# A change to a kernel

A Trainium2 kernel in raw Bass. Each change is traced through the code before it is run; then its result is given, and at the end why.

## The inputs

From the reference program:

~~~python
kernel_name = 'mk_xattn_ffn_d2_seqx_r8_d4d31c'
~~~

The reference program's inputs, by name, type and shape:

~~~text
x: float32 [16, 128, 128]
ctx_1024: float32 [16, 128, 128]
L0_xattn_Wq: float32 [128, 8]
L0_xattn_bq: float32 [8]
L0_xattn_Wout: float32 [128, 128]
L0_xattn_bout: float32 [128]
L0_ffn_fc1_A: float32 [32, 128, 64]
L0_ffn_fc1_B: float32 [32, 64, 512]
L0_ffn_fc2_A: float32 [32, 512, 64]
L0_ffn_fc2_B: float32 [32, 64, 128]
L0_ffn_fc1_logits: float32 [32]
L0_ffn_fc2_logits: float32 [32]
L1_xattn_Wq: float32 [128, 128]
L1_xattn_bq: float32 [128]
L1_xattn_Wk: float32 [128, 128]
L1_xattn_bk: float32 [128]
L1_xattn_Wv: float32 [128, 128]
L1_xattn_bv: float32 [128]
L1_xattn_Wo: float32 [128, 128]
L1_xattn_bo: float32 [128]
L1_ffn_w_r1: float32 [128, 32]
L1_ffn_b_r1: float32 [32]
L1_ffn_w_r2: float32 [32, 8]
L1_ffn_b_r2: float32 [8]
L1_ffn_w_h1: float32 [128, 32]
L1_ffn_b_h1: float32 [32]
L1_ffn_w_h2: float32 [32, 1]
L1_ffn_b_h2: float32 [1]
L1_ffn_expert_w1: float32 [8, 256, 64]
L1_ffn_expert_b1: float32 [8, 64]
L1_ffn_expert_w2: float32 [8, 64, 384]
L1_ffn_expert_b2: float32 [8, 384]
L1_ffn_w_s1: float32 [256, 64]
L1_ffn_b_s1: float32 [64]
L1_ffn_w_s2: float32 [64, 384]
L1_ffn_b_s2: float32 [384]
L1_ffn_shared_weight: float32 []
L1_ffn_w_f1: float32 [128, 256]
L1_ffn_b_f1: float32 [256]
L1_ffn_w_f2: float32 [256, 128]
L1_ffn_b_f2: float32 [128]
L1_ffn_integration_weight: float32 [128]
L1_ffn_mu: float32 [128]
~~~

## The kernel

This version passes the check below. Parts that the changes do not touch are left out, as marked.

~~~python
import numpy as np
import concourse.bass as bass
from concourse import mybir
from contextlib import ExitStack
B, S, D = 16, 128, 128
T = B * S
CH = 512
NCH = T // CH
BPC = CH // S
DH, HEADS = 8, 16
NF = S // 2 + 1
TOPK = int(2 * np.log(256))
PRIM, RANK, FF = 32, 64, 512
KC = PRIM * RANK // 128
FT = FF // 128
E, H, HT = 8, 64, 4
ITER = 2
EPS = 1e-5
NEG = -3.0e38
ORDER = (0, 7, 1, 2, 3, 4, 5, 6)
TILES = ((0, None), (1, 0), (1, 1), (2, 0), (2, 1), (3, 0), (3, 1))
NT = len(TILES)
PACK_A = [("wv", 128, D), ("wq8", 128, DH), ("bq8", 128, DH), ("log1", 128, PRIM), ("log2", 128, PRIM),
# ... lines 24 to 26 left out
VK = D + DH
VB = CH // VK
VG = -(-B // VB)
PACK_B = [("ew1", 128, 2 * E * H), ("ws1", 128, 4 * H), ("wq", 128, D), ("bq", 128, 1),
# ... lines 31 to 35 left out
PACK_C = [("ew2", 128, HT * 3 * D), ("ws2", 128, 3 * D), ("eb2", 128, 3 * D), ("bs2", 128, 3 * D)]
def columns(layout):
    at, out = 0, {}
    for name, rows, cols in layout:
        out[name] = (rows, at, cols)
        at += cols
    return out, at
def build(nc, d_xtok, d_xT, d_ctxT, d_packA, d_packB, d_packC, d_a1, d_b1, d_a2, d_b2, d_out):
    F, BF, U32 = mybir.dt.float32, mybir.dt.bfloat16, mybir.dt.uint32
    FR = mybir.dt.float32r
    ALU, ACT, AX = mybir.AluOpType, mybir.ActivationFunctionType, mybir.AxisListType
# ... lines 47 to 49 left out
    SCALE = 1.0 / float(np.sqrt(np.float32(D)))
    ctx = ExitStack()
    with ctx:
        def sb(name, shape, dt=F):
            return ctx.enter_context(nc.sbuf_tensor(name, shape, dt))
        sems = {}
        def sem(name):
            if name not in sems:
                sems[name] = ctx.enter_context(nc.semaphore(name))
            return sems[name]
# ... lines 60 to 73 left out
        PIECE = KC * 128
        ring_at = nc.sbuf_base
        ring = sb("ring", [128, 5 * PIECE])
        def b1_piece(i):
            return ring[:, i * PIECE:(i + 1) * PIECE].rearrange("p (k n) -> p k n", n=FF)
        def a2_piece(f):
            at = (f + 4) % 5
            return ring[:, at * PIECE:(at + 1) * PIECE].rearrange("p (k n) -> p k n", k=KC)
        KP = PIECE // FF
        def A(name, a=0, b=None):
            r, at, n = colA[name]
            return pA[0:r, at + a:at + (n if b is None else b)]
        def W(name, a=0, b=None):
            r, at, n = colB[name]
            return pB[0:r, at + a:at + (n if b is None else b)]
        ps = ctx.enter_context(nc.psum_tensor("ps", [128, 8 * CH], F))
        bank = [ps[:, i * CH:(i + 1) * CH] for i in range(8)]
# ... lines 91 to 140 left out
        xi = sb("xi", [128, T])
# ... lines 142 to 145 left out
        rt = sb("rt", [128, 7, B])
# ... lines 147 to 152 left out
        def C(name):
            r, at, n = colC[name]
            return ring[0:r, PC0 + at:PC0 + at + n]
        idx = ring[:, IDX0:IDX0 + T].bitcast(BF).rearrange("p (c a n) -> p c a n", c=NCH, a=2)
        m72 = xtok_f[:, 0:T // 2].bitcast(BF)
        cb = hB_f[:, :].rearrange("p (c a n) -> p c a n", c=NCH, a=2)
        onesb = sb("onesb", [128, CH], BF)
        bp_e = sb("bp_e", [128, 3 * D], BF)
        bp_s = sb("bp_s", [128, 3 * D], BF)
        piece = xtok_f[:, 0:9 * D].bitcast(BF).rearrange("p (q n) -> p q n", q=3)
        brem = ctxT[:, 2 * CH:2 * CH + 6 * D]
        iwh = sb("iwh", [128, 1])
        bh2h = sb("bh2h", [128, 1])
        half_col = sb("half_col", [128, 1])
        vT = a1_f
        hid_f = sb("hid", [128, HT * CH])
        hid = hid_f[:, :].rearrange("p (f n) -> p f n", f=HT)
        hs = wz[:, 2 * CH:3 * CH]
        hsh = sb("hsh", [128, 2, CH], FR)
        hm = (wz[:, 0:2 * CH].rearrange("p (k n) -> p k n", k=2),
              ring[:, IDX0 + T:IDX0 + T + 2 * CH].rearrange("p (k n) -> p k n", k=2))
        hm_even = sb("hm_even", [128, 2, NT, CH], FR)
# ... lines 175 to 180 left out
        def placed(name, cols, at):
            return nc.alloc_sbuf_tensor_at(name, [128, cols], FR, offset=at)[:, :]
        w1x_hi = placed("w1x_hi", W1C, b2_at)
        w1x_lo = placed("w1x_lo", W1C, pB_at + 4 * colB["ew1"][1])
        x_hi, x_lo = (placed(n, CH, xtok_at + 4 * (2 + i) * CH) for i, n in enumerate(("x_hi", "x_lo")))
        v_hi, v_lo = placed("v_hi", CH, b2_at + 4 * W1C), placed("v_lo", CH, pA_at)
        bg = kv[:, 0:6 * CH].rearrange("p (a k n) -> p a k n", a=2, k=3)
        ne = kv[:, 6 * CH:7 * CH]
        th = kv[:, 7 * CH:8 * CH]
# ... lines 190 to 193 left out
        rr = ctxT[:, 3 * CH:4 * CH]
        res = xT
        def ck(c):
            return slice(c * CH, (c + 1) * CH)
        ident = A("ident")
        block = ctx.enter_context(nc.Block())
        def hid_bank(s, j):
            return bank[(1, 0, 5, 0, 5)[j] if s == 0 else (6, 7)[j % 2]]
        def vk_bank(g):
            return bank[2 + g % 2][:, 0:VB * VK].rearrange("p (b n) -> p b n", b=VB)
        STEPS = ITER * NCH
        ALPHA, BETA, GATE = 0, 1, 2
        def parts(s):
            return (BETA, GATE) if s < NCH else (BETA, ALPHA, GATE)
        def group(s, i):
            return 2 * s + i if s < NCH else 2 * NCH + 3 * (s - NCH) + i
        def group_of(s, part):
            return group(s, parts(s).index(part))
        def owner(n):
            s = next(r for r in range(STEPS) if n < group(r, len(parts(r))))
            return s, parts(s)[n - group(s, 0)]
        LAST = group(STEPS - 1, 2)
        def group_ps(n):
            return ps[:, (n % 2) * 3 * CH:(n % 2 + 1) * 3 * CH].rearrange("p (k n) -> p k n", k=3)
        def masked(s):
            return hm_odd if s % 2 else hm_even
        SLOTS = NCH + 2
        LN = {("ffn", 0): 0, ("ffn", 1): 1}
# ... lines 222 to 226 left out
        def _(sp):
# ... lines 228 to 243 left out
            for c in range(NCH):
                sp.wait_ge(sem("res"), c + 1)
                sp.dma_start(d_out[:, ck(c)], res[:, ck(c)]).then_inc(sem("out"), 16)
            sp.wait_ge(sem("out"), 16 * NCH)
        @block.gpsimd
# ... lines 249 to 268 left out
        def _(act):
# ... lines 270 to 274 left out
            act.activation(cw[:, :, :], bank[1][0:NF, 0:2 * D].rearrange("p (a d) -> p a d", a=2),
                           ACT.Copy).then_inc(sem("cw"), 1)
            act.wait_ge(sem("wvo_ps"), 1)
            act.activation(A("wv"), bank[6][:, 0:D], ACT.Copy).then_inc(sem("wvo"), 1)
            for g in range(VG):
                b0, nb = g * VB, min(VB, B - g * VB)
# ... lines 281 to 288 left out
            act.wait_ge(sem("negmax"), 1)
            act.activation(ecor[:, 0, :], cor[:, 0, :], ACT.Exp, bias=red[:, 6:7]).then_inc(sem("ecor"), 1)
            act.wait_ge(sem("w1_ps"), 1)
            act.activation(w1[:, :], bank[6][:, :], ACT.Copy).then_inc(sem("w1"), 1)
            act.wait_ge(sem("y_ps"), 1)
            act.activation(yb[:, :], bank[4][:, 0:128], ACT.Identity, bias=A("bout")).then_inc(sem("yb"), 1)
            def ln_evac(which, c, dst):
                act.wait_ge(sem("zt_ps"), LN[which, c] + 1)
                act.activation(dst, bank[6][:, :], ACT.Copy).then_inc(sem("z"), 1)
            def z_ffn(c):
                if c >= 2:
                    act.wait_ge(sem("fh_ps"), FT * (c - 1))
                ln_evac("ffn", c, zT[:, c % 2, :])
            def z_att(c):
                if c >= 1:
                    act.wait_ge(sem("q_ps"), c)
                ln_evac("att", c, z3[:, :])
            def gelus(c, tiles):
                for f in tiles:
                    act.wait_ge(sem("fh_ps"), FT * c + f + 1)
                    if c >= 2:
                        act.wait_ge(sem("fo_ps"), c - 1)
                    act.activation(hB[:, c % 2, f, :], bank[2 + f % 2][:, :], ACT.Gelu_apprx_tanh)\
                        .then_inc(sem("fh"), 1)
            def q_evac(c):
                act.wait_ge(sem("q_ps"), c + 1)
                if c == 0:
                    act.wait_ge(sem("bqs"), 1)
                if c >= 2:
                    act.wait_ge(sem("s_ps"), c - 1)
                act.activation(qT[:, c % 2, :], bank[5][:, :], ACT.Identity, bias=bqs[:, 0:1], scale=SCALE)\
                    .then_inc(sem("q"), 1)
            def exps(c):
                act.wait_ge(sem("nmax"), c + 1)
                if c >= 2:
                    act.wait_ge(sem("pn"), c - 1)
                for j in range(BPC):
                    act.activation(prob[:, c % 2, j, :], bank[7][:, j * S:(j + 1) * S], ACT.Exp,
                                   bias=nmax[:, c % 2, j:j + 1], accum_out=psum_[:, c % 2, j:j + 1])\
                        .then_inc(sem("prob"), 1)
            def r1_gelu(c):
                act.wait_ge(sem("r1_ps"), c + 1)
                if c >= 2:
                    act.wait_ge(sem("lg_ps"), c - 1)
                act.activation(r1[0:32, c % 2, :], bank[4][0:32, :], ACT.Gelu, bias=W("br1"))\
                    .then_inc(sem("r1"), 1)
            def second_exp(c, n=1):
                act.wait_ge(sem("dl"), c + n)
                t = slice(c * BPC, (c + n) * BPC)
                act.activation(rt[:, 6, t], rt[:, 4, t], ACT.Exp).then_inc(sem("de"), 1)
            def expand_evac(c, ba, bb):
                if c == 0:
                    act.wait_ge(sem("bp"), 2)
                    act.wait_ge(sem("ew2_lo"), 2)
                for k in range(2):
                    act.wait_ge(sem("idx_ps"), 2 * c + k + 1)
                    act.activation(idx[:, c, k, :], bank[(ba, bb)[k]][:, :], ACT.Copy)\
                        .then_inc(sem("idx"), 1)
            def weights_evac(c, ba, bb):
                for k in range(2):
                    act.wait_ge(sem("c_ps"), 2 * c + k + 1)
                    act.activation(cb[:, c, k, :], bank[(ba, bb)[k]][:, :], ACT.Copy).then_inc(sem("cb"), 1)
            def hidden_gelus(s, tiles=range(HT + 1)):
                for j in tiles:
                    act.wait_ge(sem("hid_ps"), 5 * s + j + 1)
                    if j == HT:
                        if s >= 1:
                            act.wait_ge(sem("hsl"), s)
                        act.activation(hs, hid_bank(s, HT), ACT.Gelu, bias=W("bs1")).then_inc(sem("hs"), 1)
                    else:
                        if s >= 1:
                            act.wait_ge(sem("hm") if j else sem("hlo"), HT * (s - 1) + j + 1)
                        act.activation(hid[:, j, :], hid_bank(s, j), ACT.Gelu,
                                       bias=W("eb1", j, j + 1)).then_inc(sem("hid"), 1)
            z_ffn(0)
            gelus(0, (0, 1))
            act.wait_ge(sem("w2_ps"), 1)
            act.activation(w2[:, :, :], bank[7][:, :].rearrange("p (a d) -> p a d", a=FT), ACT.Copy)\
                .then_inc(sem("w2"), 1)
            gelus(0, (2, 3))
            z_ffn(1)
            for t in range(SLOTS):
# ... lines 371 to 392 left out
                if t == 0:
                    act.wait_ge(sem("in_C"), 16)
                    act.activation(ew2_hi[:, :], C("ew2"), ACT.Copy).then_inc(sem("ew2_hi"), 1)
                    act.activation(ws2_hi[:, :], C("ws2"), ACT.Copy).then_inc(sem("ew2_hi"), 1)
                if t == 1:
                    act.wait_ge(sem("in_B"), 16)
                    act.activation(swc[:, 0:1], W("sw"), ACT.Exp, scale=-1.0).then_inc(sem("swe"), 1)
                    act.activation(w1x_hi, pB[:, colB["ew1"][1]:colB["ew1"][1] + W1C], ACT.Copy)\
                        .then_inc(sem("w1x_hi"), 1)
# ... lines 402 to 404 left out
                    expand_evac(t - 3, 2, 3)
                if q:
                    ln_evac("rt", t - 2, xi[:, ck(t - 2)])
                if q:
                    r1_gelu(t - 2)
                if x and t < SLOTS - 1:
                    weights_evac(t - 3, 2, 3)
                if t == SLOTS - 2:
                    hidden_gelus(0, (0, 1))
            def refine1(s):
                for j in range(2):
                    act.wait_ge(sem("f1_ps"), 2 * s + j + 1)
                    if s >= 1:
                        act.wait_ge(sem("f2_ps"), s)
                    act.activation(fh[:, j, :], bank[7 - j], ACT.Gelu, bias=W("bf1", j, j + 1))\
                        .then_inc(sem("fhg"), 1)
            def halt1(s):
                act.wait_ge(sem("h1_ps"), s + 1)
                if s >= 1:
                    act.wait_ge(sem("h2_ps"), s)
                act.activation(h1, bank[7][0:32, :], ACT.Gelu, bias=W("bh1")).then_inc(sem("h1"), 1)
            def refine2(s):
                act.wait_ge(sem("h2_ps"), s + 1)
                if s >= 1:
                    act.wait_ge(sem("rr"), 2 * s)
                act.activation(th, bank[6], ACT.Tanh, bias=bh2h[:, 0:1], scale=0.5)\
                    .then_inc(sem("th"), 1)
            def squashed(s, part):
                n = group_of(s, part)
                act.wait_ge(sem("part_ps"), n + 1)
                if s >= 1:
                    act.wait_ge(sem("xn"), s)
                if part == BETA:
                    act.activation(bg[:, 0], group_ps(n), ACT.Softplus).then_inc(sem("squash"), 1)
                else:
                    out = al if part == ALPHA else bg[:, 1]
                    act.activation(out, group_ps(n), ACT.Tanh, scale=0.5).then_inc(sem("squash"), 1)
            def last_gate():
                n = group_of(STEPS - 1, GATE)
                for k in range(3):
                    act.wait_ge(sem("stream_ps"), k + 1)
                    act.activation(bg[:, 1, k], group_ps(n)[:, k, :], ACT.Tanh, scale=0.5)\
                        .then_inc(sem("stream"), 1)
            for s in range(STEPS):
                if s + 1 < STEPS:
                    hidden_gelus(s + 1)
                if s == 0:
                    second_exp(NCH - 2, 2)
                if s == 1:
                    weights_evac(NCH - 1, 7, 6)
                if s >= 2:
                    refine2(s - 2)
                squashed(s, BETA)
                if s >= 1:
                    refine1(s - 1)
                if s == 0:
                    expand_evac(NCH - 1, 7, 6)
                    weights_evac(NCH - 2, 7, 6)
                squashed(s, parts(s)[1])
                if s >= 1:
                    halt1(s - 1)
                if NCH <= s < STEPS - 1:
# ... lines 467 to 473 left out
        def _(dve):
            chain = [0]
            def link(ins):
                chain[0] += 1
                ins.then_inc(sem("dve_chain"), 1)
                dve.wait_ge(sem("dve_chain"), chain[0])
# ... lines 480 to 581 left out
            def ln_stats(which, c):
                n = LN[which, c]
                t = bank[n % 2]
                dve.wait_ge(sem("tok_ps"), n + 1)
                for j in range(BPC):
                    dve.bn_stats(lst[:, n % 2, j, :], t[:, j * D:(j + 1) * D]).then_inc(sem("lst"), 1)
                for j in range(BPC):
                    dve.wait_ge(sem("lst"), BPC * n + j + 1)
                    dve.bn_aggr(lmv[:, n % 2, j, :], lst[:, n % 2, j, :]).then_inc(sem("lmv"), 1)
                dve.wait_ge(sem("lmv"), BPC * (n + 1))
                dve.tensor_scalar(lve[:, n % 2, :], lmv[:, n % 2, :, 1], EPS, None, ALU.add)\
                    .then_inc(sem("lve"), 1)
            def ln_scale(which, c):
                n = LN[which, c]
                t = bank[n % 2]
                dve.wait_ge(sem("lrs"), n + 1)
                if n >= 2:
                    dve.wait_ge(sem("zt_ps"), n - 1)
                for j in range(BPC):
                    dve.tensor_scalar(ztok[:, n % 2, j, :], t[:, j * D:(j + 1) * D], lmv[:, n % 2, j, 0:1],
                                      lrs[:, n % 2, j:j + 1], ALU.subtract, ALU.mult)\
                        .then_inc(sem("ztok"), 1)
            def ffn_add(c):
                dve.wait_ge(sem("fo_ps"), c + 1)
                dve.tensor_tensor(xT[:, ck(c)], bank[4][:, :], xT[:, ck(c)], ALU.add)\
                    .then_inc(sem("x2"), 1)
            def att_max(c):
                dve.wait_ge(sem("s_ps"), c + 1)
                dve.tensor_reduce(nmax[:, c % 2, :], bank[7][:, :].rearrange("p (b k) -> p b k", b=BPC),
                                  AX.X, ALU.max, negate=True).then_inc(sem("nmax"), 1)
            def att_norm(c):
                dve.wait_ge(sem("prob"), BPC * (c + 1))
                link(dve.reciprocal(prec[:, c % 2, :], psum_[:, c % 2, :]))
                if c >= 2:
                    dve.wait_ge(sem("pt_ps"), c - 1)
                dve.tensor_tensor(pn[:, c % 2], prob[:, c % 2],
                                  prec[:, c % 2, :].unsqueeze(2).to_broadcast([128, BPC, S]), ALU.mult)\
                    .then_inc(sem("pn"), 1)
            def att_pt(c):
                dve.wait_ge(sem("pt_ps"), c + 1)
                if c >= 2:
                    dve.wait_ge(sem("o_ps"), c - 1)
                dve.tensor_copy(pT[:, c % 2], bank[5][:, :].rearrange("p (b k) -> p b k", b=BPC))\
                    .then_inc(sem("pT"), 1)
            def att_add(c):
                dve.wait_ge(sem("o_ps"), c + 1)
                dve.scalar_tensor_tensor(xT[:, ck(c)], bank[7][:, :], bvo[:, 0:1], xT[:, ck(c)],
                                         ALU.add, ALU.add).then_inc(sem("x3"), 1)
            def route(c):
                t = slice(c * BPC, (c + 1) * BPC)
                iota = W("iota").unsqueeze(1).to_broadcast([128, BPC, E])
                def spread(i):
                    return rt[:, i, t].unsqueeze(2).to_broadcast([128, BPC, E])
                dve.wait_ge(sem("lg_ps"), c + 1)
                dve.tensor_copy(lg[:, t, :], bank[4][:, 0:BPC * E].rearrange("p (b e) -> p b e", b=BPC))\
                    .then_inc(sem("lg"), 1)
                dve.wait_ge(sem("lg"), c + 1)
                link(dve.tensor_reduce(rt[:, 0, t], lg[:, t, :], AX.X, ALU.max))
                link(dve.tensor_tensor(eq[:, :, :], lg[:, t, :], spread(0), ALU.is_equal))
                link(dve.tensor_tensor(eq[:, :, :], eq[:, :, :], iota, ALU.mult))
                link(dve.tensor_reduce(rt[:, 1, t], eq[:, :, :], AX.X, ALU.min))
                link(dve.tensor_tensor(eq[:, :, :], iota, spread(1), ALU.is_equal))
                link(dve.scalar_tensor_tensor(lg[:, t, :], eq[:, :, :], NEG, lg[:, t, :], ALU.mult, ALU.add))
                link(dve.tensor_reduce(rt[:, 2, t], lg[:, t, :], AX.X, ALU.max))
                dve.tensor_tensor(rt[:, 4, t], rt[:, 2, t], rt[:, 0, t], ALU.subtract).then_inc(sem("dl"), 1)
                link(dve.tensor_tensor(eq[:, :, :], lg[:, t, :], spread(2), ALU.is_equal))
                link(dve.tensor_tensor(eq[:, :, :], eq[:, :, :], iota, ALU.mult))
                link(dve.tensor_reduce(rt[:, 3, t], eq[:, :, :], AX.X, ALU.min))
                dve.tensor_tensor(tif[:, t, 0], rt[:, 1, t], rt[:, 3, t], ALU.min).then_inc(sem("tif"), 1)
                dve.tensor_tensor(tif[:, t, 1], rt[:, 1, t], rt[:, 3, t], ALU.max).then_inc(sem("tif"), 1)
                link(dve.tensor_tensor(rt[:, 5, t], rt[:, 1, t], rt[:, 3, t], ALU.is_lt))
            def weigh(c, n=1):
# ... lines 654 to 666 left out
            def slot_masks(c):
                dve.wait_ge(sem("idx"), 2 * c + 2)
                for k in range(2):
                    p = slice(64 * k, 64 * k + 64)
                    dve.tensor_scalar(m72[p, ck(c)], idx[p, c, k, :], W("bias_expert")[p], None, ALU.is_equal)\
                        .then_inc(sem("m72"), 1)
            def kept(s, j):
                c = s % NCH
                dve.wait_ge(sem("hid"), HT * s + j + 1)
                if j == 0:
                    dve.wait_ge(sem("idx"), 2 * (c + 1))
                    for k in range(2):
                        p = slice(64 * k, 64 * k + 64)
                        dve.scalar_tensor_tensor(hid[p, 0, :], idx[p, c, k, :], W("tile_expert", 0, 1)[p],
                                                 hid[p, 0, :], ALU.is_equal, ALU.mult)\
                            .then_inc(sem("hm" if k else "hm_half"), 1)
                else:
                    if s >= 1 or j == 3:
                        dve.wait_ge(sem("hlo"), HT * s + (0, -1, 2)[j - 1])
                    dve.scalar_tensor_tensor(hm[j % 2], idx[:, c, :, :], W("tile_expert", j, j + 1),
                                             hid[:, j, :].unsqueeze(1).to_broadcast([128, 2, CH]),
                                             ALU.is_equal, ALU.mult).then_inc(sem("hm"), 1)
            def lower(s, j):
                out = masked(s)
                dve.wait_ge(sem("hm"), HT * s + j + 1)
                if j == 0:
                    dve.wait_ge(sem("hm_half"), s + 1)
                    if s >= 2:
                        dve.wait_ge(sem("part_ps"), group(s - 1, 0))
                dve.tensor_copy(out[:, 0, 2 * j - 1:2 * j + 1, :] if j else out[:, 0, 0, :],
                                hm[j % 2] if j else hid[:, 0, :]).then_inc(sem("hhi"), 1)
                dve.wait_ge(sem("hhi"), HT * s + j + 1)
                if j:
                    i = slice(2 * j - 1, 2 * j + 1)
                    dve.tensor_tensor(out[:, 1, i, :], hm[j % 2], out[:, 0, i, :].bitcast(F), ALU.subtract)\
                        .then_inc(sem("hlo"), 1)
                else:
                    dve.tensor_tensor(out[:, 1, 0, :], hid[:, 0, :], out[:, 0, 0, :].bitcast(F), ALU.subtract)\
                        .then_inc(sem("hlo"), 1)
            def state_split(s):
                c = s % NCH
                if s >= 1:
                    dve.wait_ge(sem("hid_ps"), 5 * s)
                if s >= NCH:
                    dve.wait_ge(sem("xi"), c + 1)
                dve.tensor_copy(x_hi, xi[:, ck(c)]).then_inc(sem("xhi"), 1)
                if s >= NCH:
                    dve.wait_ge(sem("v1"), c + 1)
                    dve.tensor_copy(v_hi, vT[:, ck(c)]).then_inc(sem("vhi"), 1)
                dve.wait_ge(sem("xhi"), s + 1)
                dve.tensor_tensor(x_lo, xi[:, ck(c)], x_hi.bitcast(F), ALU.subtract).then_inc(sem("xlo"), 1)
                if s >= NCH:
                    dve.wait_ge(sem("vhi"), c + 1)
                    dve.tensor_tensor(v_lo, vT[:, ck(c)], v_hi.bitcast(F), ALU.subtract).then_inc(sem("vlo"), 1)
            def hidden_masked(s, next_state):
                kept(s, 0)
                kept(s, 1)
                if s == 1:
# ... lines 725 to 727 left out
                    state_split(s + 1)
                lower(s, 0)
                lower(s, 1)
                kept(s, 3)
                lower(s, 2)
                shared_halves(s)
                lower(s, 3)
            def shared_halves(s):
                dve.wait_ge(sem("hs"), s + 1)
                if s >= 2:
                    dve.wait_ge(sem("part_ps"), group(s - 1, 0))
                dve.tensor_copy(hsh[:, s % 2, :], hs).then_inc(sem("hsu"), 1)
                dve.wait_ge(sem("hsu"), s + 1)
                dve.tensor_tensor(hsh[64:128, s % 2, :], hs[64:128, :], hsh[64:128, s % 2, :].bitcast(F),
                                  ALU.subtract).then_inc(sem("hsl"), 1)
            ln_stats("ffn", 0)
            ln_scale("ffn", 0)
            def consts():
                dve.wait_ge(sem("in_B"), 16)
                dve.tensor_scalar(bqs[:, :], W("bq"), SCALE, None, ALU.mult).then_inc(sem("bqs"), 1)
                dve.tensor_scalar(iwh[:, :], W("iw"), 0.5, None, ALU.mult).then_inc(sem("consts"), 1)
                dve.tensor_scalar(bh2h[:, :], W("bh2"), 0.5, None, ALU.mult).then_inc(sem("consts"), 1)
            def shared_share():
                dve.wait_ge(sem("swe"), 1)
                link(dve.tensor_scalar(swc[:, 1:2], swc[:, 0:1], 1.0, None, ALU.add))
                link(dve.reciprocal(swc[:, 2:3], swc[:, 1:2]))
                link(dve.tensor_scalar(swc[:, 3:4], swc[:, 2:3], -1.0, 1.0, ALU.mult, ALU.add))
            def bias_parts():
                for name, sel, out in (("eb2", "sel_e", bp_e), ("bs2", "sel_s", bp_s)):
                    link(dve.tensor_copy(piece[:, 0, 0:3 * D], C(name)))
                    link(dve.tensor_tensor(brem[:, 0:3 * D], C(name), piece[:, 0, 0:3 * D], ALU.subtract))
# ... lines 759 to 765 left out
                    dve.scalar_tensor_tensor(out[:, :], piece[:, 2, 0:3 * D], W(sel, 2, 3), out[:, :],
                                             ALU.mult, ALU.add).then_inc(sem("bp"), 1)
                    dve.wait_ge(sem("bp"), 2 if name == "bs2" else 1)
            consts()
            ln_stats("ffn", 1)
            ln_scale("ffn", 1)
            for t in range(SLOTS):
# ... lines 773 to 805 left out
                if t == 2:
                    shared_share()
                    dve.wait_ge(sem("w1x_hi"), 1)
                    dve.tensor_tensor(w1x_lo, pB[:, colB["ew1"][1]:colB["ew1"][1] + W1C],
                                      w1x_hi.bitcast(F), ALU.subtract).then_inc(sem("w1x_lo"), 1)
                if a:
                    att_pt(t - 1)
                if t == 3:
                    dve.wait_ge(sem("z"), LN["rt", 0] + 1)
                    state_split(0)
                if f:
# ... lines 817 to 822 left out
                    ln_scale("att", t)
            kept(0, 2)
            lower(0, 1)
            kept(0, 3)
            state_split(1)
            lower(0, 2)
            shared_halves(0)
            lower(0, 3)
            route(NCH - 1)
            dve.wait_ge(sem("consts"), 2)
            def stepped(s):
                c, it2 = s % NCH, s >= NCH
                x, v = xi[:, ck(c)], vT[:, ck(c)]
                def thrice(a):
                    return a.unsqueeze(1).to_broadcast([128, 3, CH])
                link(dve.tensor_scalar(ne, x, W("mu"), -1.0, ALU.subtract, ALU.mult))
                dve.wait_ge(sem("squash"), group_of(s, BETA) + 1)
                if it2:
                    link(dve.tensor_tensor(bg[:, 0], bg[:, 0], thrice(ne), ALU.mult))
                    dve.wait_ge(sem("squash"), group_of(s, ALPHA) + 1)
                    link(dve.scalar_tensor_tensor(al, al, 1.0, thrice(v), ALU.add, ALU.mult))
                    link(dve.scalar_tensor_tensor(al, al, 0.5, bg[:, 0], ALU.mult, ALU.add))
                    link(dve.tensor_tensor(al[:, 1:3], al[:, 1:3], cb[:, c], ALU.mult))
                    if s == STEPS - 1:
                        return
                    dve.wait_ge(sem("squash"), group_of(s, GATE) + 1)
                    link(dve.scalar_tensor_tensor(bg[:, 1], bg[:, 1], 1.0, al, ALU.add, ALU.mult))
                    both = bg[:, 1]
                    link(dve.scalar_tensor_tensor(both[:, 0], both[:, 0], swc[:, 2:3], both[:, 1],
                                                  ALU.mult, ALU.add))
                    link(dve.tensor_tensor(both[:, 0], both[:, 0], both[:, 2], ALU.add))
                else:
                    dve.wait_ge(sem("squash"), group_of(s, GATE) + 1)
                    dve.wait_ge(sem("cb"), 2 * (c + 1))
                    link(dve.tensor_tensor(bg[:, 0, 1:3], bg[:, 0, 1:3], cb[:, c], ALU.mult))
                    link(dve.scalar_tensor_tensor(bg[:, 1], bg[:, 1], 1.0, bg[:, 0], ALU.add, ALU.mult))
                    link(dve.scalar_tensor_tensor(bg[:, :, 0], bg[:, :, 0], swc[:, 2:3], bg[:, :, 1],
                                                  ALU.mult, ALU.add))
                    link(dve.tensor_tensor(bg[:, :, 0], bg[:, :, 0], bg[:, :, 2], ALU.add))
                    dve.tensor_tensor(v, bg[:, 0, 0], ne, ALU.mult).then_inc(sem("v1"), 1)
                    link(dve.tensor_tensor(bg[:, 1, 0], bg[:, 1, 0], ne, ALU.mult))
                if s >= 1:
                    dve.wait_ge(sem("h1_ps"), s)
                dve.scalar_tensor_tensor(xn, bg[:, 1, 0], 0.05, x, ALU.mult, ALU.add).then_inc(sem("xn"), 1)
# ... lines 867 to 872 left out
                        .then_inc(sem("gated"), 1)
                    dve.wait_ge(sem("gated"), k + 1)
                    if k == 1:
                        link(dve.scalar_tensor_tensor(g[:, 0], g[:, 0], swc[:, 2:3], g[:, 1], ALU.mult, ALU.add))
                        link(dve.scalar_tensor_tensor(g[:, 0], g[:, 0], 0.05, x, ALU.mult, ALU.add))
                dve.wait_ge(sem("h1_ps"), s)
                dve.scalar_tensor_tensor(xn, g[:, 2], 0.05, g[:, 0], ALU.mult, ALU.add).then_inc(sem("xn"), 1)
            def refine(s):
                c = s % NCH
                dve.wait_ge(sem("f2_ps"), s + 1)
                if s >= 1:
                    dve.wait_ge(sem("xi"), s)
                dve.tensor_scalar(rr, bank[7], W("bf2"), iwh[:, 0:1], ALU.add, ALU.mult).then_inc(sem("rr"), 1)
                dve.wait_ge(sem("rr"), 2 * s + 1)
                dve.wait_ge(sem("th"), s + 1)
                dve.scalar_tensor_tensor(rr, th, 1.0, rr, ALU.add, ALU.mult).then_inc(sem("rr"), 1)
                dve.wait_ge(sem("rr"), 2 * s + 2)
                dve.tensor_tensor(xi[:, ck(c)], xi[:, ck(c)], rr, ALU.add).then_inc(sem("xi"), 1)
                if s >= NCH:
                    dve.wait_ge(sem("xi"), s + 1)
                    dve.tensor_tensor(res[:, ck(c)], xi[:, ck(c)], xT[:, ck(c)], ALU.add)\
                        .then_inc(sem("res"), 1)
            for s in range(STEPS):
                if s >= 1:
                    stepped(s - 1)
                if s >= 2:
# ... lines 899 to 908 left out
        def _(pe):
            def mm(out, lhsT, rhs, start=True, stop=True):
                return pe.matmul(out, lhsT, rhs, start=start, stop=stop)
# ... lines 912 to 931 left out
            for c in range(NCH):
                if c >= 2:
                    pe.wait_ge(sem("k"), c - 1)
                if c == 1:
                    pe.wait_ge(sem("bvo"), 1)
                mm(bank[6 + c % 2][:, :], A("wk"), ctxT[:, ck(c)]).then_inc(sem("k_ps"), 1)
            pe.wait_ge(sem("in_x"), 16)
            for b in range(B):
                last = mm(bank[0][:, b * DH:(b + 1) * DH], xT[:, b * S:(b + 1) * S], A("wq8"))
            last.then_inc(sem("q8_ps"), 1)
            def compose_w1(i):
                pe.wait_ge(sem(f"in_b1_{i}"), 16)
                for k in range(i * KP, (i + 1) * KP):
                    last = mm(bank[6][:, :], a1[:, k, :], b1_piece(i)[:, k % KP, :],
                              start=k == 0, stop=k == KC - 1)
                last.then_inc(sem("w1_ps" if i == KC // KP - 1 else "w1_piece"), 1)
            pe.wait_ge(sem("a1s"), 1)
            pe.wait_ge(sem("k"), NCH)
# ... lines 950 to 964 left out
            def compose_w2(f):
                pe.wait_ge(sem(f"in_a2_{f}"), 16)
                for k in range(KC):
                    last = mm(bank[7][:, f * D:(f + 1) * D], a2_piece(f)[:, k, :], b2[:, k, :],
                              start=k == 0, stop=k == KC - 1)
                if f == FT - 1:
                    last.then_inc(sem("w2_ps"), 1)
            def ln_tok(which, c, ready):
                n = LN[which, c]
                pe.wait_ge(sem(ready), c + 1)
                if n >= 2:
                    pe.wait_ge(sem("ztok"), BPC * (n - 1))
                for j in range(BPC):
                    t = c * BPC + j
                    last = pe.transpose(bank[n % 2][:, j * 128:(j + 1) * 128], xT[:, t * 128:(t + 1) * 128],
                                        ident)
                last.then_inc(sem("tok_ps"), 1)
            def ln_zt(which, c):
                n = LN[which, c]
                pe.wait_ge(sem("ztok"), BPC * (n + 1))
                if n == 0:
                    pe.wait_ge(sem("w1"), 1)
                else:
                    pe.wait_ge(sem("z"), n)
                for j in range(BPC):
                    last = pe.transpose(bank[6][:, j * 128:(j + 1) * 128], ztok[:, n % 2, j, :], ident)
                last.then_inc(sem("zt_ps"), 1)
            def ffn_up(c, tiles):
                pe.wait_ge(sem("z"), LN["ffn", c] + 1)
                for f in tiles:
                    n = FT * c + f
                    if n >= 2:
                        pe.wait_ge(sem("fh"), n - 1)
                    mm(bank[2 + f % 2][:, :], w1[:, f * 128:(f + 1) * 128], zT[:, c % 2, :])\
                        .then_inc(sem("fh_ps"), 1)
            def ffn_down(c, tiles):
                if c >= 1:
                    pe.wait_ge(sem("x2"), c)
                if c >= 3:
                    pe.wait_ge(sem("lg"), c - 2)
                for f in tiles:
                    pe.wait_ge(sem("fh"), FT * c + f + 1)
                    last = mm(bank[4][:, :], w2[:, f, :], hB[:, c % 2, f, :],
                              start=f == 0, stop=f == FT - 1)
                if f == FT - 1:
                    last.then_inc(sem("fo_ps"), 1)
            def q_proj(c):
                pe.wait_ge(sem("z"), LN["att", c] + 1)
                if c >= 1:
                    pe.wait_ge(sem("pT"), c)
                mm(bank[5][:, :], W("wq"), z3[:, :]).then_inc(sem("q_ps"), 1)
            def scores(c):
                pe.wait_ge(sem("q"), c + 1)
                if c >= 1:
                    pe.wait_ge(sem("x3"), c)
                for j in range(BPC):
                    b = c * BPC + j
                    last = mm(bank[7][:, j * S:(j + 1) * S], qT[:, c % 2, j * S:(j + 1) * S],
                              kT[:, b * S:(b + 1) * S])
                last.then_inc(sem("s_ps"), 1)
            def probs_t(c):
                pe.wait_ge(sem("pn"), c + 1)
                for j in range(BPC):
                    last = pe.transpose(bank[5][:, j * S:(j + 1) * S], pn[:, c % 2, j, :], ident)
                last.then_inc(sem("pt_ps"), 1)
            def att_v(c):
                pe.wait_ge(sem("pT"), c + 1)
                for j in range(BPC):
                    b = c * BPC + j
                    last = mm(bank[7][:, j * S:(j + 1) * S], vtok[:, b, :], pT[:, c % 2, j, :])
                last.then_inc(sem("o_ps"), 1)
            def router1(c):
                pe.wait_ge(sem("z"), LN["rt", c] + 1)
                pe.wait_ge(sem("x2"), min(c + 3, NCH))
                if c >= 1:
                    pe.wait_ge(sem("lg"), c)
                mm(bank[4][0:32, :], W("wr1"), xi[:, ck(c)]).then_inc(sem("r1_ps"), 1)
            def router2(c):
                pe.wait_ge(sem("r1"), c + 1)
                for j in range(BPC):
                    last = mm(bank[4][:, j * E:(j + 1) * E], r1[:, c % 2, j * 128:(j + 1) * 128], W("wr2"))
                last.then_inc(sem("lg_ps"), 1)
            def expand(c, ba, bb):
                pe.wait_ge(sem("tif"), 2 * c + 2)
                for k in range(2):
                    for j in range(BPC):
                        t = c * BPC + j
                        last = pe.transpose(bank[(ba, bb)[k]][:, j * 128:(j + 1) * 128],
                                            tif[:, t, k:k + 1].to_broadcast([128, 128]), ident)
                    last.then_inc(sem("idx_ps"), 1)
            def expand_weights(c, ba, bb):
                pe.wait_ge(sem("cf2"), 2 * (min(c, NCH - 2) + 1))
                for k in range(2):
                    pe.wait_ge(sem("idx"), 2 * c + k + 1)
                    for j in range(BPC):
                        t = c * BPC + j
                        last = pe.transpose(bank[(ba, bb)[k]][:, j * 128:(j + 1) * 128],
                                            cf2[:, k, t:t + 1].to_broadcast([128, 128]), ident)
                    last.then_inc(sem("c_ps"), 1)
            def hidden(s, tiles=range(HT + 1)):
# ... lines 1065 to 1069 left out
                for j in tiles:
# ... lines 1071 to 1075 left out
                    elif s == 0:
                        pe.wait_ge(sem("ztok"), BPC * (LN[("rt", NCH - 2) if j else ("att", NCH - 1)] + 1))
                    elif s == 2:
                        pe.wait_ge(sem("cb"), 2 * (NCH - 1))
# ... lines 1080 to 1088 left out
                    if it2:
# ... lines 1090 to 1092 left out
                        last = mm(out, w1x_hi[:, w], v_lo, start=False)
                    last.then_inc(sem("hid_ps"), 1)
            pe.wait_ge(sem("cw"), 1)
            pe.wait_ge(sem("v"), VG)
# ... lines 1097 to 1174 left out
            pe.wait_ge(sem("ew2_lo"), 2)
            def controls(s, part, between=None):
                c = s % NCH
                n = group_of(s, part)
                o = slice(part * D, (part + 1) * D)
                sh, lo, hi = (bank[3 * (n % 2) + k] for k in range(3))
                top, bot = slice(0, 64), slice(64, 128)
                m = masked(s)
                h = hsh[:, s % 2, :]
                def weights(w, j):
                    return w[:, j * 3 * D + part * D:j * 3 * D + (part + 1) * D]
                if n >= 2:
                    pe.wait_ge(sem("squash"), n - 1)
                pe.wait_ge(sem("m72"), 2 * (c + 1))
                pe.wait_ge(sem("hsl"), s + 1)
                pe.wait_ge(sem("hlo"), HT * s + 1)
                w_hi, w_lo = weights(ew2_hi, 0), weights(ew2_lo, 0)
                mm(lo, bp_e[top, o], m72[top, ck(c)], stop=False)
                mm(hi, bp_e[bot, o], m72[bot, ck(c)], stop=False)
                mm(lo, w_hi[top, :], m[top, 0, 0, :], start=False, stop=False)
                mm(hi, w_hi[bot, :], m[bot, 0, 0, :], start=False, stop=False)
                mm(lo, w_lo[top, :], m[top, 0, 0, :], start=False, stop=False)
                mm(hi, w_lo[bot, :], m[bot, 0, 0, :], start=False, stop=False)
                mm(lo, w_hi[top, :], m[top, 1, 0, :], start=False, stop=False)
                mm(hi, w_hi[bot, :], m[bot, 1, 0, :], start=False, stop=False)
                mm(sh, ws2_lo[top, o], h[top, :], stop=False)
                mm(sh, bp_s[top, o], onesb[top, :], start=False, stop=False)
                last = mm(sh, ws2_hi[:, o], h, start=False)
                if n == LAST:
                    last.then_inc(sem("stream_ps"), 1)
                for i in (1, 3, 5, 2, 4, 6) if n == LAST else range(1, NT):
                    j, k = TILES[i]
                    if i == 4 and between:
                        between()
                    pe.wait_ge(sem("hlo"), HT * s + j + 1)
                    out = hi if k else lo
                    mm(out, weights(ew2_hi, j), m[:, 0, i, :], start=False, stop=False)
                    mm(out, weights(ew2_lo, j), m[:, 0, i, :], start=False, stop=False)
                    last = mm(out, weights(ew2_hi, j), m[:, 1, i, :], start=False, stop=j == HT - 1)
                    if n == LAST and j == HT - 1:
                        last.then_inc(sem("stream_ps"), 1)
                if n != LAST:
                    last.then_inc(sem("part_ps"), 1)
            def refine_a(s):
                pe.wait_ge(sem("xn"), s + 1)
                for j in range(2):
                    if s >= 1:
                        pe.wait_ge(sem("th" if j else "rr"), s if j else 2 * s - 1)
                    else:
                        pe.wait_ge(sem("cb"), 2 * NCH - 1 + j)
                    mm(bank[7 - j], W("wf1", j * 128, (j + 1) * 128), xn).then_inc(sem("f1_ps"), 1)
            def halt_a(s):
                pe.wait_ge(sem("fhg"), 2 * s + 1)
                mm(bank[7][0:32, :], W("wh1"), xn).then_inc(sem("h1_ps"), 1)
            def refine_b(s):
                pe.wait_ge(sem("fhg"), 2 * s + 2)
                pe.wait_ge(sem("h1"), s + 1)
                if s + 3 < STEPS:
                    pe.wait_ge(sem("hid"), HT * (s + 4))
                for j in range(2):
                    last = mm(bank[7], W("wf2", j * 128, (j + 1) * 128), fh[:, j, :],
                              start=j == 0, stop=j == 1)
                last.then_inc(sem("f2_ps"), 1)
                if s + 3 < STEPS:
                    pe.wait_ge(sem("hs"), s + 4)
                mm(bank[6], W("wh2").to_broadcast([32, 128]), h1).then_inc(sem("h2_ps"), 1)
            for s in range(STEPS):
                if s + 1 < STEPS:
                    hidden(s + 1)
                if s >= 2:
                    refine_b(s - 2)
                def weights_3():
                    pe.wait_ge(sem("hid"), 3 * HT)
                    pe.wait_ge(sem("hs"), 3)
                    expand_weights(NCH - 1, 7, 6)
                def weights_2():
                    pe.wait_ge(sem("idx"), 2 * NCH)
                    expand_weights(NCH - 2, 7, 6)
                def halt():
                    halt_a(s - 1)
                controls(s, BETA, weights_3 if s == 1 else None)
                if s == 0:
                    pe.wait_ge(sem("hid"), 2 * HT)
                    pe.wait_ge(sem("hs"), 2)
                    expand(NCH - 1, 7, 6)
                else:
                    refine_a(s - 1)
                controls(s, parts(s)[1], halt if s else weights_2)
                if s == STEPS - 1:
                    refine_b(s - 1)
                if s >= NCH:
                    controls(s, GATE)
            refine_a(STEPS - 1)
            halt_a(STEPS - 1)
            refine_b(STEPS - 1)
def kernel(**inputs):
# ... lines 1271 to 1274 left out
    def col(a, rows=128):
        return np.ascontiguousarray(a.reshape(-1, rows).T)
    def rep(a):
        return np.ascontiguousarray(np.broadcast_to(a.reshape(1, -1), (128, a.size)))
# ... lines 1279 to 1290 left out
    def thrice(a, starts):
        out = np.zeros((128, a.shape[1]), f32)
        for start in starts:
            for q in range(3):
                out[start + q * a.shape[0]:start + (q + 1) * a.shape[0]] = a
        return out
    def halves(a):
        return np.concatenate([a, a], axis=-1)
# ... lines 1299 to 1311 left out
        bs1=col(halves(x("b_s1"))),
# ... lines 1313 to 1316 left out
        iw=col(x("integration_weight")), mu=col(x("mu")), sw=rep(x("shared_weight")))
    def pack(layout):
        at, total = columns(layout)
        out = np.zeros((128, total), f32)
        for name, (rows, a, cols) in at.items():
            out[0:rows, a:a + cols] = parts[name]
        return out
    def rows(a):
        return np.ascontiguousarray(a.reshape(KC, 128, -1).transpose(1, 0, 2))
# ... lines 1326 to 1337 left out
    args = [nc.dram_tensor(k, a.shape, mybir.dt.from_np(a.dtype), kind="ExternalInput").ap()
            for k, a in arrays.items()]
    out = nc.dram_tensor("outT", (D, T), mybir.dt.float32, kind="ExternalOutput").ap()
# ... lines 1341 to 1345 left out
~~~

## The check

Each version is built for the chip and then run in the instruction-level simulator with its race detector on. The run must end, and the outputs must be finite and agree with the reference within bounds. A version can fail by a data race, a semaphore race, a deadlock, NaN or inf, wrong values, a read of memory that it has not written, or a refusal by the build. The simulator fills memory that was never written with NaN and refuses most reads of bytes that still belong to an earlier tile.

## Change 1, to the kernel above

~~~diff
--- before.py
+++ after.py
@@ -162,6 +162,7 @@
         piece = xtok_f[:, 0:9 * D].bitcast(BF).rearrange("p (q n) -> p q n", q=3)
         brem = ctxT[:, 2 * CH:2 * CH + 6 * D]
         iwh = sb("iwh", [128, 1])
+        bfi = sb("bfi", [128, 1])
         bh2h = sb("bh2h", [128, 1])
         half_col = sb("half_col", [128, 1])
         vT = a1_f
@@ -355,6 +356,10 @@
                         if s >= 1:
                             act.wait_ge(sem("hsl"), s)
                         act.activation(hs, hid_bank(s, HT), ACT.Gelu, bias=W("bs1")).then_inc(sem("hs"), 1)
+                        if s >= 2:
+                            act.wait_ge(sem("part_ps"), group(s - 1, 0))
+                        act.activation(hsh[:, s % 2, :], hid_bank(s, HT), ACT.Gelu, bias=W("bs1"))\
+                            .then_inc(sem("hsu"), 1)
                     else:
                         if s >= 1:
                             act.wait_ge(sem("hm") if j else sem("hlo"), HT * (s - 1) + j + 1)
@@ -411,6 +416,15 @@
                     weights_evac(t - 3, 2, 3)
                 if t == SLOTS - 2:
                     hidden_gelus(0, (0, 1))
+            def state_high(s):
+                c = s % NCH
+                act.wait_ge(sem("hid_ps"), 5 * s)
+                if s >= NCH:
+                    act.wait_ge(sem("xi"), c + 1)
+                act.activation(x_hi, xi[:, ck(c)], ACT.Copy).then_inc(sem("xhi"), 1)
+                if s >= NCH:
+                    act.wait_ge(sem("v1"), c + 1)
+                    act.activation(v_hi, vT[:, ck(c)], ACT.Copy).then_inc(sem("vhi"), 1)
             def refine1(s):
                 for j in range(2):
                     act.wait_ge(sem("f1_ps"), 2 * s + j + 1)
@@ -424,16 +438,26 @@
                     act.wait_ge(sem("h2_ps"), s)
                 act.activation(h1, bank[7][0:32, :], ACT.Gelu, bias=W("bh1")).then_inc(sem("h1"), 1)
             def refine2(s):
+                act.wait_ge(sem("f2_ps"), s + 1)
+                if s >= 1:
+                    act.wait_ge(sem("xi"), s)
+                act.activation(rr, bank[7], ACT.Identity, bias=bfi[:, 0:1], scale=iwh[:, 0:1])\
+                    .then_inc(sem("rr"), 1)
                 act.wait_ge(sem("h2_ps"), s + 1)
-                if s >= 1:
-                    act.wait_ge(sem("rr"), 2 * s)
                 act.activation(th, bank[6], ACT.Tanh, bias=bh2h[:, 0:1], scale=0.5)\
                     .then_inc(sem("th"), 1)
             def squashed(s, part):
                 n = group_of(s, part)
-                act.wait_ge(sem("part_ps"), n + 1)
                 if s >= 1:
                     act.wait_ge(sem("xn"), s)
+                if part == BETA:
+                    if s >= NCH:
+                        act.wait_ge(sem("xi"), s % NCH + 1)
+                    else:
+                        act.wait_ge(sem("z"), LN["rt", s] + 1)
+                    act.activation(ne, xi[:, ck(s % NCH)], ACT.Identity, bias=W("mu"), scale=-1.0)\
+                        .then_inc(sem("ne"), 1)
+                act.wait_ge(sem("part_ps"), n + 1)
                 if part == BETA:
                     act.activation(bg[:, 0], group_ps(n), ACT.Softplus).then_inc(sem("squash"), 1)
                 else:
@@ -448,6 +472,8 @@
             for s in range(STEPS):
                 if s + 1 < STEPS:
                     hidden_gelus(s + 1)
+                if s + 2 < STEPS:
+                    state_high(s + 2)
                 if s == 0:
                     second_exp(NCH - 2, 2)
                 if s == 1:
@@ -707,12 +733,8 @@
                 c = s % NCH
                 if s >= 1:
                     dve.wait_ge(sem("hid_ps"), 5 * s)
-                if s >= NCH:
-                    dve.wait_ge(sem("xi"), c + 1)
-                dve.tensor_copy(x_hi, xi[:, ck(c)]).then_inc(sem("xhi"), 1)
-                if s >= NCH:
-                    dve.wait_ge(sem("v1"), c + 1)
-                    dve.tensor_copy(v_hi, vT[:, ck(c)]).then_inc(sem("vhi"), 1)
+                if s < 2:
+                    dve.tensor_copy(x_hi, xi[:, ck(c)]).then_inc(sem("xhi"), 1)
                 dve.wait_ge(sem("xhi"), s + 1)
                 dve.tensor_tensor(x_lo, xi[:, ck(c)], x_hi.bitcast(F), ALU.subtract).then_inc(sem("xlo"), 1)
                 if s >= NCH:
@@ -734,9 +756,6 @@
                 lower(s, 3)
             def shared_halves(s):
                 dve.wait_ge(sem("hs"), s + 1)
-                if s >= 2:
-                    dve.wait_ge(sem("part_ps"), group(s - 1, 0))
-                dve.tensor_copy(hsh[:, s % 2, :], hs).then_inc(sem("hsu"), 1)
                 dve.wait_ge(sem("hsu"), s + 1)
                 dve.tensor_tensor(hsh[64:128, s % 2, :], hs[64:128, :], hsh[64:128, s % 2, :].bitcast(F),
                                   ALU.subtract).then_inc(sem("hsl"), 1)
@@ -746,6 +765,7 @@
                 dve.wait_ge(sem("in_B"), 16)
                 dve.tensor_scalar(bqs[:, :], W("bq"), SCALE, None, ALU.mult).then_inc(sem("bqs"), 1)
                 dve.tensor_scalar(iwh[:, :], W("iw"), 0.5, None, ALU.mult).then_inc(sem("consts"), 1)
+                dve.tensor_scalar(bfi[:, :], W("bf2"), W("iw"), 0.5, ALU.mult, ALU.mult).then_inc(sem("consts"), 1)
                 dve.tensor_scalar(bh2h[:, :], W("bh2"), 0.5, None, ALU.mult).then_inc(sem("consts"), 1)
             def shared_share():
                 dve.wait_ge(sem("swe"), 1)
@@ -835,7 +855,7 @@
                 x, v = xi[:, ck(c)], vT[:, ck(c)]
                 def thrice(a):
                     return a.unsqueeze(1).to_broadcast([128, 3, CH])
-                link(dve.tensor_scalar(ne, x, W("mu"), -1.0, ALU.subtract, ALU.mult))
+                dve.wait_ge(sem("ne"), s + 1)
                 dve.wait_ge(sem("squash"), group_of(s, BETA) + 1)
                 if it2:
                     link(dve.tensor_tensor(bg[:, 0], bg[:, 0], thrice(ne), ALU.mult))
@@ -879,14 +899,9 @@
                 dve.scalar_tensor_tensor(xn, g[:, 2], 0.05, g[:, 0], ALU.mult, ALU.add).then_inc(sem("xn"), 1)
             def refine(s):
                 c = s % NCH
-                dve.wait_ge(sem("f2_ps"), s + 1)
-                if s >= 1:
-                    dve.wait_ge(sem("xi"), s)
-                dve.tensor_scalar(rr, bank[7], W("bf2"), iwh[:, 0:1], ALU.add, ALU.mult).then_inc(sem("rr"), 1)
-                dve.wait_ge(sem("rr"), 2 * s + 1)
+                dve.wait_ge(sem("rr"), s + 1)
                 dve.wait_ge(sem("th"), s + 1)
-                dve.scalar_tensor_tensor(rr, th, 1.0, rr, ALU.add, ALU.mult).then_inc(sem("rr"), 1)
-                dve.wait_ge(sem("rr"), 2 * s + 2)
+                link(dve.scalar_tensor_tensor(rr, th, 1.0, rr, ALU.add, ALU.mult))
                 dve.tensor_tensor(xi[:, ck(c)], xi[:, ck(c)], rr, ALU.add).then_inc(sem("xi"), 1)
                 if s >= NCH:
                     dve.wait_ge(sem("xi"), s + 1)
@@ -1219,7 +1234,7 @@
                 pe.wait_ge(sem("xn"), s + 1)
                 for j in range(2):
                     if s >= 1:
-                        pe.wait_ge(sem("th" if j else "rr"), s if j else 2 * s - 1)
+                        pe.wait_ge(sem("th" if j else "rr"), s)
                     else:
                         pe.wait_ge(sem("cb"), 2 * NCH - 1 + j)
                     mm(bank[7 - j], W("wf1", j * 128, (j + 1) * 128), xn).then_inc(sem("f1_ps"), 1)
@@ -1236,7 +1251,7 @@
                               start=j == 0, stop=j == 1)
                 last.then_inc(sem("f2_ps"), 1)
                 if s + 3 < STEPS:
-                    pe.wait_ge(sem("hs"), s + 4)
+                    pe.wait_ge(sem("hsu"), s + 4)
                 mm(bank[6], W("wh2").to_broadcast([32, 128]), h1).then_inc(sem("h2_ps"), 1)
             for s in range(STEPS):
                 if s + 1 < STEPS:
@@ -1245,7 +1260,7 @@
                     refine_b(s - 2)
                 def weights_3():
                     pe.wait_ge(sem("hid"), 3 * HT)
-                    pe.wait_ge(sem("hs"), 3)
+                    pe.wait_ge(sem("hsu"), 3)
                     expand_weights(NCH - 1, 7, 6)
                 def weights_2():
                     pe.wait_ge(sem("idx"), 2 * NCH)
@@ -1255,7 +1270,7 @@
                 controls(s, BETA, weights_3 if s == 1 else None)
                 if s == 0:
                     pe.wait_ge(sem("hid"), 2 * HT)
-                    pe.wait_ge(sem("hs"), 2)
+                    pe.wait_ge(sem("hsu"), 2)
                     expand(NCH - 1, 7, 6)
                 else:
                     refine_a(s - 1)
~~~

### Trace

1. The diff, hunk by hunk.
   - New SBUF column `bfi` [128,1].
   - `hidden_gelus`, j == HT: a second Gelu from `hid_bank(s, HT)` into `hsh[:, s % 2]`, inc `hsu`, with a `part_ps` wait for s >= 2.
   - New ACT function `state_high(s)`: writes `x_hi` and `v_hi`; waits `hid_ps`, `xi`, `v1`; incs `xhi`, `vhi`.
   - `refine2`: ACT now writes `rr` from bank 7 and incs `rr`.
   - `squashed`, BETA: ACT writes `ne` and incs the new `ne`.
   - The ACT step loop calls `state_high(s + 2)` after `hidden_gelus(s + 1)`.
   - `state_split`: DVE writes `x_hi` only for s < 2, and `v_hi` never.
   - `shared_halves`: copy and `part_ps` wait removed.
   - `consts`: a third inc of `consts`.
   - `stepped`: waits `ne` instead of computing it.
   - `refine`: one `rr` wait, then a linked update.
   - PE: `refine_a` counts `rr` by s; three `hs` waits become `hsu`.

2. Constants. T = 16*128 = 2048, CH = 512, NCH = 4, STEPS = 8, HT = 4. group(0,0) = 0, group(1,0) = 2, group(4,0) = 8, group(5,0) = 11. `bfi` adds 4 bytes per partition, so space growth is small.

3. Do the new formulas agree? `ne` was (x - mu) * -1; Identity with scale -1 and bias mu gives mu - x, the same. `rr` was (f2 + bf2) * iw/2; it is now f2 * iwh + bfi with bfi = bf2 * iw * 0.5, the same. The Trainium skill's ScalarE page gives `func(scale * in + bias)` with [128,1] pointers allowed for both. Reading PSUM and writing SBUF is legal for ScalarE. Values agree.

4. Does `consts` break? DVE still waits for 2 of now 3 incs, so `bh2h` is the one left beyond the wait. Its reader is ACT in `refine2(0)`, which comes after waits such as `hsl` and `xn` on far later DVE work. The VectorE queue is strict FIFO by the Trainium skill's page on PSUM, which alone gives issue order. The cumulative counts here (`ztok`, `hlo`, all from DVE) use increments arriving in that order. `iwh` and `bfi` are likewise read by ACT only, after the same waits. No fault is shown at this place.

5. Is `hsh` safe? The ACT write for s = 2 waits `hsl` >= 2, so DVE has finished with both earlier halves, and `part_ps` >= group(1,0) = 2, so the PE reads of `hsh[:, 0]` in step 0 are over. At s = 7 it waits group(6,0) = 14, all groups of steps up to 5. That Gelu is issued in ACT iteration 6, after every squash of step 5, so the PE can reach 14. DVE's subtraction waits both `hs` and `hsu`.

6. Can the PE overwrite the bank between the two Gelus? For s = 0 the bank is 5; group 1 uses it as `hi`, and `controls` waits `hsl` >= 1, which follows `hsu` >= 1. For s = 1 and later the bank is 6; `expand` waits `hsu` >= 2, `weights_3` waits 3, and `refine_b(0)` waits 4, `refine_b(4)` waits 8. The waits inside `hidden` are partly left out and are not judged.

7. `ne` and its place in `kv`: at s = 0 it is written before the `part_ps` wait, after `hidden_gelus(1)` has met `hid_ps` >= 10. PE matmuls complete in program order, and the attention matmuls precede those. For s >= 1 the `xn` >= s wait puts the write after `stepped(s-1)`. At s = 4, BETA waits `xi` >= 1, placed in iteration 4 behind `refine2(2)`, so that wait alone asks nothing later of ACT.

8. `state_high`, first trips. ACT iteration 0 issues `state_high(2)`: `hid_ps` >= 10, which `hidden(0)` and `hidden(1)` give; no `xi` wait since 2 < 4. Iteration 1 issues `state_high(3)`: `hid_ps` >= 15, given by `hidden(2)`. The previous readers of `x_hi`, PE and DVE's `x_lo` subtraction, both come before that count if `hidden` waits for `xlo`, a line left out.

9. `state_high`, middle trip. In iteration 2 the order on ACT is `hidden_gelus(3)`, then `state_high(4)`, then, under `if s >= 2`, `refine2(0)`. `state_high(4)` has s = 4 >= NCH and c = 0, so it runs `act.wait_ge(sem("xi"), c + 1)`, that is `xi` >= 1. Who gives the first `xi`? The printed increment is the last one in DVE's `refine(0)`: `dve.tensor_tensor(xi[:, ck(c)], ..., rr, ALU.add).then_inc(sem("xi"), 1)`.

10. What stands before it? `refine(0)` runs `dve.wait_ge(sem("rr"), s + 1)` and `dve.wait_ge(sem("th"), s + 1)`, both >= 1. `rr` and `th` are incremented in ACT's `refine2(0)`, behind `state_high(4)` on the same queue. ACT cannot pass its wait on `xi`, so `rr` and `th` stay at 0, DVE stops in `refine(0)`, and `xi` stays at 0.

11. Could another caller break the cycle? `refine2` and `state_high` are defined after the SLOTS loop, so no earlier call of `refine2` exists. The left-out lines 467 to 473 follow later. `last_stepped` and `hidden_masked` are partly left out, but an `xi` inc there would upset the counts that `refine` relied on (`xi` >= s before step s). The old code had this same `xi` wait on DVE, whose queue did not hold `refine2`, so it closed there. The new placement asks ACT for `xi` of refine s-2 one call before ACT issues that refinement.

12. Remaining: `refine_a` waits `rr` >= s, matching one inc per step now; at s = 1 it would need `refine2(0)`, which never issues.

13. Weighing. The races examined close on printed waits. The cycle ACT `xi` >= 1, then DVE `rr`/`th` >= 1, then ACT `refine2(0)` holds on every schedule and is met in step iteration 2, before any output is stored. The forecast is a deadlock.

Verdict before the run: it deadlocks (chance of passing: 3 in 100).

### Result

The version deadlocked.

~~~text
DeadlockException: Deadlock detected!
simulate(): machine quiescent with 17 timeline(s) still parked — deadlock:
  Core 0: DVE waits for ACT, ACT waits for DVE.
  Core 0: DVE is stuck at I-1478 (EventSemaphore, just before kernel.py:904): rr (Sem194) is 0 and must be >= 1. ACT I-421 (Activation, kernel.py:444) would add 1, but comes 2 instructions after I-417, where ACT is stuck; 7 more instructions would add to it.
  Core 0: ACT is stuck at I-417 (Activation, kernel.py:424): xi (Sem190) is 0 and must be >= 1. DVE I-1481 (TensorTensor, kernel.py:905) would add 1, but comes 2 instructions after I-1478, where DVE is stuck; 7 more instructions would add to it.
  Core 0: SP is stuck at I-81 (DMACopy, kernel.py:247): res (Sem119) is 0 and must be >= 1. DVE I-1733 (TensorTensor, kernel.py:908) would add 1, but comes 151 instructions after I-1478, where DVE is stuck; 
~~~

## Trying a fix

Steps 9 to 11 found it. ACT I-417 (line 424) is `state_high(4)`, lacking `xi` >= 1. DVE I-1478 lacks `rr` >= 1 in `refine(0)`. ACT I-421 (line 444), in `refine2(0)`, would supply it two instructions too late. The cut SP line only follows.

~~~diff
--- before.py
+++ after.py
@@ -473,6 +473,4 @@
                 if s + 1 < STEPS:
                     hidden_gelus(s + 1)
-                if s + 2 < STEPS:
-                    state_high(s + 2)
                 if s == 0:
                     second_exp(NCH - 2, 2)
@@ -481,4 +479,6 @@
                 if s >= 2:
                     refine2(s - 2)
+                if s + 2 < STEPS:
+                    state_high(s + 2)
                 squashed(s, BETA)
                 if s >= 1:
~~~

ACT now issues `refine2(s - 2)` before `state_high(s + 2)` asks for `xi` >= s - 1, so `refine(s - 2)` can finish. At s = 1 the call also falls behind `weights_evac(NCH - 1, 7, 6)`, whose PE transposes need only step 1's `hlo`, and `state_split(2)` is fed in iteration 0. No count or space changes. A left-out wait in `hidden` or a race in later steps remains the risk; passing is likelier. Chance of passing: 80 in 100.

The patched version passed the check.

The run confirms that the cycle is gone and that no second fault that the check finds hid behind it; the patched version was not run on a chip. The patch cures the fault: wherever `refine2(s - 2)` is called, `s + 2 >= NCH` holds, so `state_high(s + 2)` has the `xi` wait and must follow it. The try also rests on where DVE calls `refine` in its step loop, which is among the left-out lines 899 to 908; the run bears that place out. For s < 2 the call could have stayed ahead of `second_exp` and `weights_evac`. The forecast's "need only step 1's `hlo`" is false: `weights_3` also waits for `hid`, `hsu`, `cf2` and `idx`.

## Why change 1 failed

The deciding rule comes from the code and the message: a wait must not stand ahead, on its own in-order queue, of the instruction that its increment depends on. Before the change the wait before the `x_hi` copy stood in DVE's `state_split`, so it did not stand ahead of `refine2(0)` on ACT's queue. A chip would be harmed too. The Trainium skill's hang page lists an unsatisfiable set of semaphore waits as a cause of hangs (chip: not run).

The trace in hindsight. Steps 9 and 10 decided it.

Step 13 is false in "The races examined close on printed waits": step 8 closed `x_hi` only "if `hidden` waits for `xlo`, a line left out".

Step 6 too leaves part to the lines of `hidden`, and step 11 argues about unprinted `xi` increments; the message's seven further adders besides DVE I-1481 match eight calls of `refine`. Step 4 closed `bfi` and `bh2h` through later DVE work while DVE's wait still asked for 2 of 3 `consts` increments. The patched version keeps that 2 and passes. The third increment follows the two counted ones on DVE, so it does not race with the wait.

To carry over. When a wait such as the one on `xi`, or a producer such as `rr`, moves to another engine or to another place on its queue, follow that wait's increment back through the other engine and check that nothing it needs is issued later on the waiting queue. Do this for each trip on which a conditional wait is active, starting with the first, here s + 2 = NCH.
